# A change to a kernel

A Trainium2 kernel in Tile for eight cores. Each change is traced through the code before it is run; then its result is given, and at the end why.

## The reference

~~~python
import numpy as np
import jax
import jax.numpy as jnp
def _softmax(x, axis=-1):
    return jax.nn.softmax(x, axis=axis)
def _gelu(x):
    return jax.nn.gelu(x, approximate=True)
def _silu(x):
    return jax.nn.silu(x)
def _sigmoid(x):
    return jax.nn.sigmoid(x)
def _layernorm(x, axis=-1, eps=1e-05):
    m = jnp.mean(x, axis=axis, keepdims=True)
    v = jnp.var(x, axis=axis, keepdims=True)
    return (x - m) / jnp.sqrt(v + eps)
def _scatter_add(tgt, idx, src, axis=0):
    return tgt.at[idx].add(src)
def _segment_sum(src, seg, n):
    return jax.ops.segment_sum(src, seg, n)
kernel_name = 'mk_rec_standalone_d1_rec_r8_53cfa7'
def setup_float32(seed: int=0):
    np.random.seed(seed)
    _w = jnp.asarray
    def _rec_inputs():
        import jax
        import jax.numpy as jnp
        _rk = jax.random.key(0)
        r_x = -0.000392918 + 0.999932 * jax.random.normal(jax.random.fold_in(_rk, 1), (2048, 32, 64), jnp.float32)
        return r_x
    r_x = _rec_inputs()
    def _L0_rec_setup():
        import jax, jax.numpy as jnp
        import numpy as np
        BATCH = 1024
        NUM_FIELDS = 32
        EMBED_DIM = 64
        NUM_IX = NUM_FIELDS * (NUM_FIELDS - 1) // 2
        key = jax.random.key(0)
        kx, kk = jax.random.split(key)
        x = jax.random.normal(kx, (BATCH, NUM_FIELDS, EMBED_DIM), dtype=jnp.float32)
        fan = EMBED_DIM + EMBED_DIM
        limit = float(np.sqrt(6.0 / fan))
        kernel = jax.random.uniform(kk, (EMBED_DIM, NUM_IX, EMBED_DIM), dtype=jnp.float32, minval=-limit, maxval=limit)
        return {'x': x, 'kernel': kernel}
    _L0_rec_all = _L0_rec_setup()
    _L0_rec_in = {k: v for k, v in _L0_rec_all.items() if k in ('kernel',)}
    del _L0_rec_all
    return {'r_x': r_x, 'L0_rec_kernel': _L0_rec_in['kernel']}
def reference_float32(r_x, L0_rec_kernel):
    import jax
    import jax.numpy as jnp
    def _L0_rec_ref(x, kernel):
        import jax, jax.numpy as jnp
        import numpy as np
        BATCH = 1024
        NUM_FIELDS = 32
        EMBED_DIM = 64
        NUM_IX = NUM_FIELDS * (NUM_FIELDS - 1) // 2
        num_fields = x.shape[1]
        row, col = np.triu_indices(num_fields, k=1)
        p = x[:, row]
        q = x[:, col]
        out = jnp.einsum('bni,oni,bno->bn', p, kernel, q)
        return out
    y = _L0_rec_ref(r_x, L0_rec_kernel)
    return y
_drawn_inputs = setup_float32
def setup_float32(seed=0):
    import zlib
    import numpy as np
    out = dict(_drawn_inputs(seed))
    spreads = {}
    factors = {}
    for name, (base, spread) in spreads.items():
        noise = np.random.default_rng([zlib.crc32(name.encode()), seed]).standard_normal(out[name].shape)
        drawn = base * np.exp(spread * noise) if base else spread * noise
        out[name] = jnp.asarray(drawn.astype(out[name].dtype))
    for name, factor in factors.items():
        out[name] = (out[name] * factor).astype(out[name].dtype)
    return out
def setup_inputs():
    return {k: jnp.asarray(v).astype(jnp.bfloat16) for k, v in setup_float32(0).items()}
def reference(**inputs):
    out = reference_float32(**{k: v.astype(jnp.float32) for k, v in inputs.items()})
    return jax.tree.map(lambda v: v.astype(jnp.bfloat16), out)
~~~

## The kernel

This version passes the check below.

~~~python
import ml_dtypes
import numpy as np
import concourse.bass as bass
import concourse.tile as tile
from concourse import mybir
from concourse.masks import make_identity
from concourse.replica_groups import get_cc_xor_peer_info
F, E, B = 32, 64, 256
NIX = F * (F - 1) // 2
BF = mybir.dt.bfloat16
FP = mybir.dt.float32
MUL = mybir.AluOpType.mult
ET = mybir.EngineType
CHUNKS = [(13, 12, 14, 15, 11, 10, 9, 8), (3, 2, 1, 0), (5, 4), (7, 6)]
XP = ((0, 8), (8, 12), (12, 14), (14, 16))
HEAD = [[(13, 1), (13, 2)], [(12, 2), (12, 3)], [(12, 1), (14, 1)]]
XD_WAIT = {4: 12000, 8: 8100}
def n0(r):
    return r * (F - 1) - r * (r - 1) // 2
def nof(r, c):
    return n0(r) + c - r - 1
def input_shard_spec():
    return {"r_x": (("core_a", "core_b", "hbm"), None, None)}
class Group:
    def __init__(self, ci):
        self.ci = ci
        self.cells = {}
        self.diag = False
COLS = [sum(61 - 4 * k for k in c) for c in CHUNKS]
def plan_chunk(ci, ks):
    klo, khi = min(ks), max(ks)
    last = ci == len(CHUNKS) - 1
    def group(tiles):
        g = Group(ci)
        for jj, (k, j) in enumerate(tiles):
            for h in range(2):
                g.cells[(h, jj)] = ("p", k, 2 * k + 2 * j + h)
        return g
    head = [[group(t)] for t in HEAD] if ci == 0 else []
    quads, lones, twos, ones = [], [], [], []
    for k in ks[4:] if ci == 0 else ks:
        t = [(k, j) for j in range(1, 16 - k)]
        while len(t) >= 4:
            quads.append([group(t[0:2]), group(t[2:4])])
            t = t[4:]
        if len(t) >= 2:
            twos.append(t[:2])
            t = t[2:]
        ones += t
        if len(twos) == 2:
            lo, hi = sorted(twos)
            twos = []
            quads.append([group([lo[0], hi[0]]), group([lo[1], hi[1]])])
    lones += [group(t) for t in twos]
    ones.sort(key=lambda t: ks.index(t[0]))
    lones += [group(sorted(ones[i:i + 2])) for i in range(0, len(ones), 2)]
    g = Group(ci)
    g.diag = True
    for i, d in enumerate(range(klo // 2, khi // 2 + 1)):
        g.cells[(i // 2, i % 2)] = ("d", d, None)
    lones.insert(0 if last else len(lones), g)
    items = head + quads + [[q] for q in lones]
    groups = [q for it in items for q in it]
    nlo, nhi = n0(2 * klo), n0(2 * khi + 2)
    slots, perm, s = {}, {}, 0
    for g in groups:
        for j in range(2):
            for h in range(2):
                it = g.cells.get((h, j))
                if it is None:
                    continue
                slots[it] = s
                for p in range(2):
                    if it[0] == "p":
                        n = nof(2 * it[1] + p, it[2])
                    else:
                        n = nof(4 * it[1] + 2 * p, 4 * it[1] + 2 * p + 1)
                    perm[(p, (s % 2) * 64 + s // 2)] = n - nlo
                s += 1
    assert s <= 128
    return groups, slots, s, perm, nlo, nhi, items
class Planner:
    PA, PD, AD, AP, DP = 190, 190, 140, 30, 60
    GUARD, WINDOW, GAPS, LONE = 200, 400, (), ()
    def __init__(self, items, free, xa_ready, k_ready, trs, last_direct):
        groups = [g for it in items for g in it]
        for i, g in enumerate(groups):
            g.i = i
        self.items = [[g.i for g in it] for it in items]
        self.cur = []
        self.units, self.unit_of = [], {}
        self.groups, self.xa, self.kr, self.trs, self.xd = groups, dict(xa_ready), k_ready, list(trs), {}
        self.last_direct = last_direct
        self.free = dict(free)
        self.plan = []
        self.tps = [free["pe"], free["pe"]]
        self.tpd = free["pe"]
        self.next = 0
        self.act_q, self.dve_s, self.dve_d, self.red_q = [], [], [], []
        self.dve_hi, self.act_hi, self.pe_hi = [], [], []
        self.left = {}
        for g in groups:
            self.left[g.ci] = self.left.get(g.ci, 0) + 1
        self.mults = dict(self.left)
        self.acc_free = {0: 0.0}
        self.half = None
        self.since = 0
        self.gaps = list(self.GAPS)
        self.gap = self.gaps.pop(0) if self.gaps else 2
        self.end = 0
    def need(self, g):
        t = 0.0
        for it in g.cells.values():
            if it[0] == "p":
                t = max(t, self.xa.get(it[2] // 2, 1e9), self.kr.get(it[1], 0))
            else:
                t = max(t, self.xa.get(2 * it[1], 1e9), self.xa.get(2 * it[1] + 1, 1e9))
        return t
    def partner(self, gi):
        t = 0.0
        for it in self.groups[gi].cells.values():
            t = max(t, self.xa.get(it[1], 1e9) if it[0] == "p" else self.xd.get(it[1], 1e9))
        return t
    def candidates(self):
        c = []
        pe, act, dve = self.free["pe"], self.free["act"], self.free["dve"]
        if self.cur or self.items:
            g = self.groups[self.cur[0] if self.cur else self.items[0][0]]
            t = max(pe, self.need(g))
            if self.tps:
                c.append((max(t, min(self.tps)), 0, "mm_s", None))
            busy = any(n > 0 and self.mults[ci] == 0 for ci, n in self.left.items()) or self.pe_hi
            if self.tpd is not None and not busy and self.next <= self.last_direct and self.since >= self.gap:
                i = self.pick(max(pe, self.tpd))
                if i is not None:
                    t = max(pe, self.tpd, self.need(self.groups[self.items[i][0]]))
                    if not (self.trs and self.trs[0][0] < t + 900) and (not self.tps or min(self.tps) >= t + self.GUARD):
                        c.append((t, 2, "mm_d", i))
        if self.trs and self.tpd is not None:
            c.append((max(pe, self.tpd, self.trs[0][0]), 1, "tr", None))
        if self.pe_hi and (self.tpd is not None):
            c.append((max(pe, self.tpd, self.pe_hi[0][0]), 1, "perm", None))
        for i, (t, g) in enumerate(self.red_q):
            ci = self.groups[g].ci
            if ci in self.acc_free:
                c.append((max(pe, t, self.acc_free[ci]), 3, "red", i))
        if self.act_hi:
            c.append((max(act, self.act_hi[0][0]), 0, "acc", None))
        if self.act_q:
            c.append((max(act, self.act_q[0][0]), 1, "copy", None))
        if self.dve_hi:
            c.append((max(dve, self.dve_hi[0][0]), 0, "hi", None))
        if self.dve_s:
            c.append((max(dve, self.dve_s[0][0], self.partner(self.units[self.dve_s[0][1]][0])), 1, "mul_s", None))
        if self.half is not None:
            c.append((dve, 3, "mul_rest", None))
        if self.dve_d:
            t = max(dve, self.dve_d[0][0], self.partner(self.dve_d[0][1]))
            pair = self.free["pool"] <= t and (self.half is not None or self.ready(t))
            if not pair and self.free["pool"] <= t and self.dve_s and self.dve_s[0][0] < t + self.WINDOW:
                t = max(t, self.dve_s[0][0])
                pair = True
            c.append((t, 0.5 if pair else 2, "mul_d", None))
        return c
    def run(self):
        while True:
            c = [e for e in self.candidates() if e[0] < 1e8]
            if not c:
                assert not self.items and not self.cur and not any(self.left.values())
                return sorted(self.plan, key=lambda e: e[0])
            t, _, op, arg = min(c, key=lambda e: (e[0], e[1], e[3] or 0))
            getattr(self, op)(t, arg)
    def put(self, t, eng, dur, *what):
        self.free[eng] = t + dur
        self.plan.append((t, *what))
        self.end = max(self.end, t + dur)
        return t + dur
    def n(self, g):
        return len(self.groups[g].cells) / 4
    def pick(self, t):
        ci = self.groups[self.cur[0] if self.cur else self.items[0][0]].ci
        same = [i for i, it in enumerate(self.items) if self.groups[it[0]].ci == ci]
        for i in same:
            if len(self.items[i]) == 1 and max(self.need(self.groups[self.items[i][0]]), self.partner(self.items[i][0])) <= t:
                return i
        return same[0] if same else None
    def mm_s(self, t, _):
        if not self.cur:
            self.cur = self.items.pop(0)
            if self.cur[0] in self.LONE and len(self.cur) == 2:
                self.items.insert(0, [self.cur.pop()])
            self.units.append(list(self.cur))
            for i in self.cur:
                self.unit_of[i] = len(self.units) - 1
        g = self.cur.pop(0)
        self.next += 1
        self.tps.remove(min(self.tps))
        self.since += 1
        e = self.put(t, "pe", 270 * self.n(g), "mm1", g, False)
        self.act_q.append((e + self.PA, g))
    def mm_d(self, t, i):
        it = self.items[i]
        g = it.pop(0)
        if not it:
            self.items.pop(i)
        self.next += 1
        self.unit_of[g] = len(self.units)
        self.units.append([g])
        self.tpd = None
        self.since = 0
        self.gap = self.gaps.pop(0) if self.gaps else 2
        e = self.put(t, "pe", 270 * self.n(g), "mm1", g, True)
        self.dve_d.append((e + self.PD, g))
    def tr(self, t, _):
        _, k0, nk = self.trs.pop(0)
        self.tpd = None
        e = self.put(t, "pe", 2 * nk * 70 + 220, "tr", k0, nk)
        self.dve_hi.append((e + self.PD, "xa", k0, nk))
    def perm(self, t, _):
        _, ci = self.pe_hi.pop(0)
        self.tpd = None
        e = self.put(t, "pe", 620, "perm", ci)
        if ci < len(CHUNKS) - 1:
            self.act_hi.append((e + self.PA, ci, "mine"))
        else:
            self.dve_hi.append((e + self.PD, "mine", ci, None))
    def red(self, t, i):
        _, g = self.red_q.pop(i)
        e = self.put(t, "pe", 270 * self.n(g), "red", g)
        ci = self.groups[g].ci
        self.left[ci] -= 1
        if self.left[ci] == 0:
            self.act_hi.append((e + self.PA, ci, "acc"))
    def acc(self, t, _):
        _, ci, kind = self.act_hi.pop(0)
        if kind == "mine":
            e = self.put(t, "act", 172 + COLS[ci] * 2 / 1.4, "mine", ci)
            self.tpd = e + self.AP
            self.put(max(e + 100, self.free["pool"]), "pool", 300, "send", ci)
            return
        e = self.put(t, "act", 530, "acc", ci)
        self.acc_free[ci + 1] = e + self.AP
        self.pe_hi.append((e + self.AP, ci))
    def copy(self, t, _):
        _, g = self.act_q.pop(0)
        e = self.put(t, "act", 172 + 732 * self.n(g), "copy", g)
        self.tps.append(e + self.AP)
        u = self.unit_of[g]
        if self.units[u][-1] == g:
            self.dve_s.append((e + self.AD, u))
    def mul_s(self, t, _):
        u = self.dve_s.pop(0)[1]
        e = self.put(t, "dve", 68 + 534 * sum(self.n(g) for g in self.units[u]), "mult", u, 0)
        self.done(e, u)
    def mul_d(self, t, _):
        if self.free["pool"] <= t:
            self.pool_piece(t)
        g = self.dve_d.pop(0)[1]
        e = self.put(t, "dve", 68 + 1067 * self.n(g), "mult", self.unit_of[g], 0)
        self.done(e, self.unit_of[g])
        self.tpd = e + self.DP
    def pool_piece(self, t):
        if self.half is None:
            r = self.ready(t)
            if not r:
                return
            self.dve_s.remove(r)
            self.half = [r[1], 0]
        u, lo = self.half
        e = self.put(t, "pool", 1160, "pool", u, lo)
        self.half[1] += 1
        if lo + 1 == 2 * len(self.units[u]):
            self.half = None
            self.done(e, u)
    def ready(self, t):
        for r, u in self.dve_s:
            g = self.units[u][0]
            if r <= t and self.partner(g) <= t and self.n(g) == 1 and not self.groups[g].diag:
                return r, u
    def done(self, e, u):
        for g in self.units[u]:
            self.mults[self.groups[g].ci] -= 1
            self.red_q.append((e + self.DP, g))
    def mul_rest(self, t, _):
        (u, lo), self.half = self.half, None
        e = self.put(t, "dve", 68 + 267 * (2 * len(self.units[u]) - lo), "mult", u, lo)
        self.done(max(e, self.free["pool"]), u)
    def hi(self, t, _):
        _, kind, a, b = self.dve_hi.pop(0)
        if kind == "xa":
            e = self.put(t, "dve", 64 + 133 * b, "xa", a, b)
            for k in range(a, a + b):
                self.xa[k] = e + self.DP
            for d in range(a // 8 * 4, a // 8 * 4 + 4) if a in XD_WAIT else ():
                self.xd[d] = e + XD_WAIT[a]
        else:
            e = self.put(t, "dve", 400, "mine", a)
            self.put(max(e + 100, self.free["pool"]), "pool", 300, "send", a)
        self.tpd = e + self.DP
XA0 = {14: 12100, 15: 12100}
KR0 = {13: 11800, 14: 11800, 15: 11800, 12: 12820, 11: 14440, 10: 15500, 9: 16700, 8: 18200, 3: 22300, 2: 25900, 1: 28700, 0: 31750, 5: 37060, 4: 37060, 7: 40540, 6: 40540}
TRS = [(12250, 12, 2), (13620, 8, 4), (19800, 0, 4), (19800, 4, 4)]
FREE = {"pe": 11700, "act": 12000, "dve": 12050, "pool": 13000}
LAST = 8
def best_plan(items):
    p = Planner(items, FREE, XA0, KR0, TRS, sum(len(it) for it in items) - LAST)
    return p.run(), p.units
def kernel(tc, ins, outs):
    nc = tc.nc
    x, kern = ins["r_x"], ins["L0_rec_kernel"]
    out = outs[0]
    plans = [plan_chunk(ci, c) for ci, c in enumerate(CHUNKS)]
    xf = x[:, :, :].rearrange("(t p) f e -> t p (f e)", p=128)
    kap = kern[:, :, :]
    with tc.sbuf_pool(name="const", bufs=1) as cp, tc.sbuf_pool(name="st1", bufs=8) as st1, tc.sbuf_pool(name="st2", bufs=4) as st2, tc.sbuf_pool(name="pr1", bufs=16) as pr1, tc.sbuf_pool(name="pr2", bufs=8) as pr2, tc.sbuf_pool(name="misc", bufs=2) as mp, tc.psum_pool(name="acc", bufs=1) as accp, tc.psum_pool(name="mms", bufs=2) as mms, tc.psum_pool(name="mmd", bufs=1) as mmd:
        xa = cp.tile([128, 16, B], BF, name="xa")
        xd = cp.tile([128, 8, B], BF, name="xd")
        sel = cp.tile([128, 127], BF, name="sel")
        ident = cp.tile([128, 128], BF, name="ident")
        xn = [cp.tile([128, 2, (b - a) * 128], BF, name=f"xn{a}") for a, b in XP]
        make_identity(nc, ident[:])
        nc.vector.memset(sel[:], 0.0)
        nc.vector.memset(sel[:, 63:64], 1.0)
        kts = {}
        def load_x(i, eng):
            a, b = XP[i]
            eng.dma_start(xn[i][:], xf[:, :, a * 128:b * 128].rearrange("t p f -> p t f"))
        def load_k(klo, khi, eng=nc.sync):
            nlo, nhi = n0(2 * klo), n0(2 * khi + 2)
            kt = cp.tile([128, nhi - nlo, E], BF, name=f"kt{klo}")
            for k in range(klo, khi + 1):
                kts[k] = (kt, nlo)
            src = bass.AP(kap.tensor, kap.offset + nlo * E, [[0, 2], [NIX * E, 64], [1, (nhi - nlo) * E]])
            eng.dma_start(kt[:].rearrange("p n e -> p (n e)"), src)
        def kw(r, c, h):
            kt, nlo = kts[r // 2]
            return kt[h * 64:h * 64 + 64, nof(r, c) - nlo, :]
        load_x(3, nc.sync)
        load_k(13, 15)
        load_x(2, nc.sync)
        load_k(12, 12)
        load_x(1, nc.sync)
        for k in (11, 10, 9, 8):
            load_k(k, k)
        load_x(0, nc.sync)
        load_k(3, 3)
        def load_xd(lo):
            a = lo * 8
            nc.sync.dma_start(xd[0:64, a // 2:a // 2 + 4, :], xa[0:64, a:a + 8:2, :])
            nc.sync.dma_start(xd[64:128, a // 2:a // 2 + 4, :], xa[0:64, a + 1:a + 8:2, :])
        perms = [cp.tile([128, 2, p[5] - p[4]], BF, name=f"perm{ci}") for ci, p in enumerate(plans)]
        def load_perm(ci):
            _, _, _, perm, nlo, nhi, _ = plans[ci]
            a = np.zeros((128, 2, nhi - nlo), np.float32)
            for (p, s), n in perm.items():
                a[s, p, n] = 1.0
            t = nc.inline_tensor(a.astype(ml_dtypes.bfloat16).reshape(128, -1), name=f"permt{ci}")
            nc.sync.dma_start(perms[ci][:].rearrange("p a c -> p (a c)"), t[:, :])
        mine = [cp.tile([128, 2, p[5] - p[4]], BF, name=f"mine{ci}") for ci, p in enumerate(plans)]
        every = [cp.tile([128, 8, 2, p[5] - p[4]], BF, name=f"every{ci}") for ci, p in enumerate(plans)]
        def transposes(k0, nk, pool, nm):
            tp = pool.tile([128, nk, B], BF, name=nm)
            i = [j for j, (a, b) in enumerate(XP) if a <= k0 < b][0]
            for k in range(nk):
                o = (k0 - XP[i][0] + k) * 128
                for t in range(2):
                    nc.tensor.transpose(tp[:, k, t * 128:t * 128 + 128], xn[i][:, t, o:o + 128], ident[:])
            return tp
        groups = [g for p in plans for g in p[0]]
        plan, units = best_plan([it for p in plans for it in p[6]])
        where = {g: (u, i) for u, m in enumerate(units) for i, g in enumerate(m)}
        ng = len(groups)
        acc = [accp.tile([128, 2, B], FP, name=f"acc{p}") for p in range(2)]
        started, emitted = set(), {}
        prod, staged, src = {}, {}, {}
        def mm1(gi, direct):
            g = groups[gi]
            pool, nm = (mmd, "tpd") if direct else (mms, "tps")
            tp = pool.tile([128, 2, 2, B], FP, name=nm)
            src[gi] = tp
            for j in range(2):
                for p in range(2):
                    for h in range(2):
                        it = g.cells.get((h, j))
                        if it is None:
                            continue
                        dst = tp[p * 64:p * 64 + 64, h, j, :]
                        if it[0] == "p":
                            _, k, c = it
                            hs = h * 64
                            lhs = kw(2 * k + p, c, h)
                            rhs = xa[hs:hs + 64, c // 2, :]
                        else:
                            kk = 2 * it[1] + p
                            lhs = kw(2 * kk, 2 * kk + 1, 1)
                            rhs = xa[64:128, kk, :]
                        nc.tensor.matmul(dst, lhs, rhs, start=True, stop=True, skip_group_check=True)
        def partner(g):
            if g.diag:
                d = [it[1] for it in g.cells.values()]
                return xd[:, d[0]:d[0] + len(d), :]
            ks = [g.cells[(0, j)][1] for j in range(len(g.cells) // 2)]
            if len(ks) == 1:
                return xa[:, ks[0]:ks[0] + 1, :].to_broadcast([128, 2, B])
            k0, k1 = ks
            ap = xa[:, k0:k0 + 1, :].to_broadcast([128, 2, B]) if k0 == k1 else xa[:, k0:k1 + 1:k1 - k0, :]
            return ap.unsqueeze(1).to_broadcast([128, 2, 2, B])
        def view(g, t, i=0):
            t = t[:, 2 * i:2 * i + 2]
            if g.diag:
                return t.rearrange("p h j b -> p (h j) b")[:, 0:len(g.cells), :]
            if len(g.cells) == 2:
                return t[:, :, 0, :]
            return t
        def buf(d, u, pools, nm):
            if u not in d:
                n = len(units[u])
                d[u] = pools[n - 1].tile([128, 2 * n, 2, B], BF, name=f"{nm}{n}")
            return d[u]
        def stage(gi):
            u, i = where[gi]
            nc.scalar.copy(view(groups[gi], buf(staged, u, (st1, st2), "st"), i), view(groups[gi], src[gi]))
        def mult(u, lo, hi=None, eng=nc.vector):
            g = groups[units[u][0]]
            pr = buf(prod, u, (pr1, pr2), "pr")
            st = staged.get(u, src.get(units[u][0]))
            if g.diag or len(g.cells) < 4:
                return eng.tensor_tensor(view(g, pr), view(g, st), partner(g), op=MUL)
            hi = hi or 2 * len(units[u])
            x = partner(g)[:, 0:1]
            if hi - lo > 1:
                x = x.to_broadcast([128, hi - lo, 2, B])
            return eng.tensor_tensor(pr[:, lo:hi], st[:, lo:hi], x, op=MUL)
        def red(gi):
            g = groups[gi]
            ci = g.ci
            _, slots, ns, _, _, _, _ = plans[ci]
            for j in range(2):
                for h in range(2):
                    it = g.cells.get((h, j))
                    if it is None:
                        continue
                    s = slots[it]
                    q, m = s % 2, s // 2
                    emitted[ci, q] = emitted.get((ci, q), 0) + 1
                    for p in range(2):
                        nc.tensor.matmul(acc[p][q * 64:q * 64 + 64, ci % 2, :], sel[p * 64:p * 64 + 64, 63 - m:127 - m], prod[where[gi][0]][p * 64:p * 64 + 64, 2 * where[gi][1] + h, j, :],
                                         start=(ci, p, q) not in started, stop=emitted[ci, q] == (ns + 1 - q) // 2, skip_group_check=True)
                        started.add((ci, p, q))
        accs = {}
        def acc_out(ci, last):
            a = mp.tile([128, 2, B], BF, name="accs")
            accs[ci] = a
            nc.scalar.copy(a[:, 0, :], acc[0][:, ci % 2, :])
            if last:
                nc.vector.tensor_copy(a[:, 1, :], acc[1][:, ci % 2, :])
            else:
                nc.scalar.copy(a[:, 1, :], acc[1][:, ci % 2, :])
        def perm_mm(ci):
            w = plans[ci][5] - plans[ci][4]
            o = mmd.tile([128, 2, 256], FP, name="tpd")
            for t in range(2):
                for p in range(2):
                    nc.tensor.matmul(o[:, t, 0:w], accs[ci][:, p, t * 128:t * 128 + 128], perms[ci][:, p, :], start=p == 0, stop=p == 1, skip_group_check=True)
            return o[:, :, 0:w]
        def oview(ci, r):
            nlo, nhi = plans[ci][4], plans[ci][5]
            return out[r * B:(r + 1) * B, nlo:nhi].rearrange("(t p) n -> p t n", p=128)
        def send(cc, ci):
            for arm in tc.SwitchCoreId([ET.Pool, ET.SP], n=256):
                rank = arm.logical % 8
                infos = [get_cc_xor_peer_info(arm.logical % 128 ^ rank ^ r, r, node_id_4=arm.node_id_4) for r in range(1, 8)]
                if rank:
                    i = infos[rank - 1]
                    cc.remote_dma(every[ci][:, rank], mine[ci][:], remote_sem=cc.sems[ci], pid=i.peer_pid, routing_id=i.peer_routing_id, dma_engine_mask=i.peer_dma_mask)
                    continue
                nc.sync.dma_start(oview(ci, 0), mine[ci][:])
                cc.wait_inc(cc.sems[ci], sum(bin(i.peer_dma_mask).count("1") for i in infos), acquire=[every[ci][:]])
                nlo, nhi = plans[ci][4], plans[ci][5]
                nc.sync.dma_start(out[B:, nlo:nhi].rearrange("(r p) n -> p r n", p=128), every[ci][:, 1:].rearrange("p r t n -> p (r t) n"))
        with tc.collective(replica_groups=[list(range(8))], shared_outs=[e[:] for e in every], sems=len(CHUNKS)) as cc:
            cc.wait_entry_barrier(synchronizes=[])
            with tc.manual_schedule(engines={ET.PE, ET.Activation, ET.DVE, ET.SP, ET.Pool}):
                warm = mmd.tile([128, 2, 512], FP, name="tpd")
                def dummies(n):
                    for i in range(n):
                        nc.tensor.matmul(warm[0:64, 0, 0:127], sel[:, 0:64], sel[:], start=True, stop=True, skip_group_check=True)
                dummies(17)
                tt = transposes(14, 2, mms, "tps")
                dummies(5)
                nc.vector.tensor_copy(xa[:, 14:16, :], tt[:])
                pend, prev = {}, None
                for _, op, *a in plan:
                    if op == "mm1":
                        mm1(*a)
                    elif op == "copy":
                        stage(a[0])
                    elif op == "mult":
                        prev = mult(*a)
                    elif op == "pool":
                        ins = mult(a[0], a[1], a[1] + 1, nc.gpsimd)
                        if prev is not None:
                            tc.add_manual_dep(ins.ins, prev.ins.name, mybir.DependencyInfo(mybir.DependencyClass.Sync, mybir.DependencyReason.DATA), reason="shared SBUF port")
                    elif op == "send":
                        send(cc, a[0])
                    elif op == "red":
                        red(a[0])
                    elif op == "tr":
                        pend[("x", a[0])] = transposes(a[0], a[1], mmd, "tpd")
                    elif op == "xa":
                        nc.vector.tensor_copy(xa[:, a[0]:a[0] + a[1], :], pend[("x", a[0])][:])
                        if a[0] == 8:
                            load_xd(1)
                            load_perm(0)
                            for k in (2, 1, 0):
                                load_k(k, k)
                        elif a[0] == 4:
                            load_xd(0)
                            load_perm(1)
                            load_k(4, 5)
                            load_k(6, 7)
                            load_perm(2)
                            load_perm(3)
                    elif op == "acc":
                        acc_out(a[0], a[0] == len(CHUNKS) - 1)
                    elif op == "perm":
                        pend[("m", a[0])] = perm_mm(a[0])
                    elif op == "mine":
                        eng = nc.vector.tensor_copy if a[0] == len(CHUNKS) - 1 else nc.scalar.copy
                        eng(mine[a[0]][:], pend[("m", a[0])])
~~~

## The check

Each version is built for the chip and then run in the instruction-level simulator with its race detector on. The run must end, and the outputs must be finite and agree with the reference within bounds. A version can fail by a data race, a semaphore race, a deadlock, NaN or inf, wrong values, a read of memory that it has not written, or a refusal by the build. The simulator fills memory that was never written with NaN and refuses most reads of bytes that still belong to an earlier tile. Tile gives a tile its slot at its first write; tiles of one tag take their slots in the order in which the code first writes them, while other ready work may be reordered; a deadlock over slots is found when the kernel is built.

## Change 1, to the kernel above

~~~diff
--- before.py
+++ after.py
@@ -14,7 +14,6 @@
 CHUNKS = [(13, 12, 14, 15, 11, 10, 9, 8), (3, 2, 1, 0), (5, 4), (7, 6)]
 XP = ((0, 8), (8, 12), (12, 14), (14, 16))
 HEAD = [[(13, 1), (13, 2)], [(12, 2), (12, 3)], [(12, 1), (14, 1)]]
-XD_WAIT = {4: 12000, 8: 8100}
 def n0(r):
     return r * (F - 1) - r * (r - 1) // 2
 def nof(r, c):
@@ -26,7 +25,6 @@
         self.ci = ci
         self.cells = {}
         self.diag = False
-COLS = [sum(61 - 4 * k for k in c) for c in CHUNKS]
 def plan_chunk(ci, ks):
     klo, khi = min(ks), max(ks)
     last = ci == len(CHUNKS) - 1
@@ -79,232 +77,40 @@
                 s += 1
     assert s <= 128
     return groups, slots, s, perm, nlo, nhi, items
-class Planner:
-    PA, PD, AD, AP, DP = 190, 190, 140, 30, 60
-    GUARD, WINDOW, GAPS, LONE = 200, 400, (), ()
-    def __init__(self, items, free, xa_ready, k_ready, trs, last_direct):
-        groups = [g for it in items for g in it]
-        for i, g in enumerate(groups):
-            g.i = i
-        self.items = [[g.i for g in it] for it in items]
-        self.cur = []
-        self.units, self.unit_of = [], {}
-        self.groups, self.xa, self.kr, self.trs, self.xd = groups, dict(xa_ready), k_ready, list(trs), {}
-        self.last_direct = last_direct
-        self.free = dict(free)
-        self.plan = []
-        self.tps = [free["pe"], free["pe"]]
-        self.tpd = free["pe"]
-        self.next = 0
-        self.act_q, self.dve_s, self.dve_d, self.red_q = [], [], [], []
-        self.dve_hi, self.act_hi, self.pe_hi = [], [], []
-        self.left = {}
-        for g in groups:
-            self.left[g.ci] = self.left.get(g.ci, 0) + 1
-        self.mults = dict(self.left)
-        self.acc_free = {0: 0.0}
-        self.half = None
-        self.since = 0
-        self.gaps = list(self.GAPS)
-        self.gap = self.gaps.pop(0) if self.gaps else 2
-        self.end = 0
-    def need(self, g):
-        t = 0.0
-        for it in g.cells.values():
-            if it[0] == "p":
-                t = max(t, self.xa.get(it[2] // 2, 1e9), self.kr.get(it[1], 0))
-            else:
-                t = max(t, self.xa.get(2 * it[1], 1e9), self.xa.get(2 * it[1] + 1, 1e9))
-        return t
-    def partner(self, gi):
-        t = 0.0
-        for it in self.groups[gi].cells.values():
-            t = max(t, self.xa.get(it[1], 1e9) if it[0] == "p" else self.xd.get(it[1], 1e9))
-        return t
-    def candidates(self):
-        c = []
-        pe, act, dve = self.free["pe"], self.free["act"], self.free["dve"]
-        if self.cur or self.items:
-            g = self.groups[self.cur[0] if self.cur else self.items[0][0]]
-            t = max(pe, self.need(g))
-            if self.tps:
-                c.append((max(t, min(self.tps)), 0, "mm_s", None))
-            busy = any(n > 0 and self.mults[ci] == 0 for ci, n in self.left.items()) or self.pe_hi
-            if self.tpd is not None and not busy and self.next <= self.last_direct and self.since >= self.gap:
-                i = self.pick(max(pe, self.tpd))
-                if i is not None:
-                    t = max(pe, self.tpd, self.need(self.groups[self.items[i][0]]))
-                    if not (self.trs and self.trs[0][0] < t + 900) and (not self.tps or min(self.tps) >= t + self.GUARD):
-                        c.append((t, 2, "mm_d", i))
-        if self.trs and self.tpd is not None:
-            c.append((max(pe, self.tpd, self.trs[0][0]), 1, "tr", None))
-        if self.pe_hi and (self.tpd is not None):
-            c.append((max(pe, self.tpd, self.pe_hi[0][0]), 1, "perm", None))
-        for i, (t, g) in enumerate(self.red_q):
-            ci = self.groups[g].ci
-            if ci in self.acc_free:
-                c.append((max(pe, t, self.acc_free[ci]), 3, "red", i))
-        if self.act_hi:
-            c.append((max(act, self.act_hi[0][0]), 0, "acc", None))
-        if self.act_q:
-            c.append((max(act, self.act_q[0][0]), 1, "copy", None))
-        if self.dve_hi:
-            c.append((max(dve, self.dve_hi[0][0]), 0, "hi", None))
-        if self.dve_s:
-            c.append((max(dve, self.dve_s[0][0], self.partner(self.units[self.dve_s[0][1]][0])), 1, "mul_s", None))
-        if self.half is not None:
-            c.append((dve, 3, "mul_rest", None))
-        if self.dve_d:
-            t = max(dve, self.dve_d[0][0], self.partner(self.dve_d[0][1]))
-            pair = self.free["pool"] <= t and (self.half is not None or self.ready(t))
-            if not pair and self.free["pool"] <= t and self.dve_s and self.dve_s[0][0] < t + self.WINDOW:
-                t = max(t, self.dve_s[0][0])
-                pair = True
-            c.append((t, 0.5 if pair else 2, "mul_d", None))
-        return c
-    def run(self):
-        while True:
-            c = [e for e in self.candidates() if e[0] < 1e8]
-            if not c:
-                assert not self.items and not self.cur and not any(self.left.values())
-                return sorted(self.plan, key=lambda e: e[0])
-            t, _, op, arg = min(c, key=lambda e: (e[0], e[1], e[3] or 0))
-            getattr(self, op)(t, arg)
-    def put(self, t, eng, dur, *what):
-        self.free[eng] = t + dur
-        self.plan.append((t, *what))
-        self.end = max(self.end, t + dur)
-        return t + dur
-    def n(self, g):
-        return len(self.groups[g].cells) / 4
-    def pick(self, t):
-        ci = self.groups[self.cur[0] if self.cur else self.items[0][0]].ci
-        same = [i for i, it in enumerate(self.items) if self.groups[it[0]].ci == ci]
-        for i in same:
-            if len(self.items[i]) == 1 and max(self.need(self.groups[self.items[i][0]]), self.partner(self.items[i][0])) <= t:
-                return i
-        return same[0] if same else None
-    def mm_s(self, t, _):
-        if not self.cur:
-            self.cur = self.items.pop(0)
-            if self.cur[0] in self.LONE and len(self.cur) == 2:
-                self.items.insert(0, [self.cur.pop()])
-            self.units.append(list(self.cur))
-            for i in self.cur:
-                self.unit_of[i] = len(self.units) - 1
-        g = self.cur.pop(0)
-        self.next += 1
-        self.tps.remove(min(self.tps))
-        self.since += 1
-        e = self.put(t, "pe", 270 * self.n(g), "mm1", g, False)
-        self.act_q.append((e + self.PA, g))
-    def mm_d(self, t, i):
-        it = self.items[i]
-        g = it.pop(0)
-        if not it:
-            self.items.pop(i)
-        self.next += 1
-        self.unit_of[g] = len(self.units)
-        self.units.append([g])
-        self.tpd = None
-        self.since = 0
-        self.gap = self.gaps.pop(0) if self.gaps else 2
-        e = self.put(t, "pe", 270 * self.n(g), "mm1", g, True)
-        self.dve_d.append((e + self.PD, g))
-    def tr(self, t, _):
-        _, k0, nk = self.trs.pop(0)
-        self.tpd = None
-        e = self.put(t, "pe", 2 * nk * 70 + 220, "tr", k0, nk)
-        self.dve_hi.append((e + self.PD, "xa", k0, nk))
-    def perm(self, t, _):
-        _, ci = self.pe_hi.pop(0)
-        self.tpd = None
-        e = self.put(t, "pe", 620, "perm", ci)
-        if ci < len(CHUNKS) - 1:
-            self.act_hi.append((e + self.PA, ci, "mine"))
+UNITS = """
+0 1 34+37 28 5 4 13 17 20 8 21 49+48 24 26+22 31 32 19 15+18 16 46 41 14 27 6 47 40 2 59+61 53 54 30 44 38 50
+51+52 35+33 36 62 55 45+43 63 56+58 57 11+12 60 64 3 23+25 39 9+10 29 42 7
+"""
+ORDER = """
+m0 t12 k12 c0 m1 x0 c1 t8 m2 k8 c2 m3 x1 M4 m6 p26 c3 c6 r0 m8 x5 x46 M5 c8 m7 r3 p9 c7 x4 x23 m11 M13 r1 m12
+r4 c11 m9 p9 x6 t0 c12 r13 c9 x52 m14 c14 x26 k0 x43 r8 r5 m10 c10 t4 m20 k4 r7 c20 M17 m18 c18 x21 m15 p49 x7
+c15 r11 x49 M21 m26 r12 c26 m25 c25 r14 r10 r2 m22 p8 x10 M24 r6 r9 x17 c22 m23 a0 p8 x12 c23 b0 m29 x13 o0
+x47 M31 m28 r24 c29 p50 m30 r18 r23 c28 r17 x14 m42 c30 M19 c42 m34 r21 x3 m39 r22 c34 r28 p50 x16 M16 c39 m36
+c36 r15 x51 x30 m32 c32 r31 p36 r42 x18 M41 m37 x48 m38 p36 x20 c37 r19 x15 c38 r26 M27 m47 p2 x22 c47 r20 m35
+c35 x32 r32 M40 m43 p2 r36 c43 m51 x25 r30 c51 r27 M54 x2 m33 x29 r29 x24 r39 M53 m46 r38 r34 c33 r16 x28 c46
+m52 M44 x35 r41 m45 r25 c52 m62 p34 c45 c62 r37 r33 r40 x31 r35 x34 x19 M50 a1 m48 m49 r51 r54 c48 p39 x33 r52
+r44 b1 c49 x37 o1 x39 m61 r46 m59 r53 M55 c61 r47 r43 m56 x11 c59 r49 r45 r50 r48 m58 c56 a2 p27 x38 M57 m60
+c58 x27 r55 p41 r61 c60 x42 r59 m64 b2 r62 c64 m63 x41 r57 r58 c63 r56 x44 x45 x40 o2 r60 r64 r63 a3 b3 o3
+"""
+TR = {12: 2, 8: 4, 0: 4, 4: 4}
+def schedule():
+    units = [[int(g) for g in u.split("+")] for u in UNITS.split()]
+    pooled, ops = {}, []
+    for w in ORDER.split():
+        op, a = w[0], int(w[1:])
+        if op in "mM":
+            ops.append(("mm1", a, op == "M"))
+        elif op == "p":
+            ops.append(("pool", a, pooled.get(a, 0)))
+            pooled[a] = pooled.get(a, 0) + 1
+        elif op == "x":
+            ops.append(("mult", a, pooled.get(a, 0)))
+        elif op == "o":
+            ops += [("mine", a), ("send", a)]
         else:
-            self.dve_hi.append((e + self.PD, "mine", ci, None))
-    def red(self, t, i):
-        _, g = self.red_q.pop(i)
-        e = self.put(t, "pe", 270 * self.n(g), "red", g)
-        ci = self.groups[g].ci
-        self.left[ci] -= 1
-        if self.left[ci] == 0:
-            self.act_hi.append((e + self.PA, ci, "acc"))
-    def acc(self, t, _):
-        _, ci, kind = self.act_hi.pop(0)
-        if kind == "mine":
-            e = self.put(t, "act", 172 + COLS[ci] * 2 / 1.4, "mine", ci)
-            self.tpd = e + self.AP
-            self.put(max(e + 100, self.free["pool"]), "pool", 300, "send", ci)
-            return
-        e = self.put(t, "act", 530, "acc", ci)
-        self.acc_free[ci + 1] = e + self.AP
-        self.pe_hi.append((e + self.AP, ci))
-    def copy(self, t, _):
-        _, g = self.act_q.pop(0)
-        e = self.put(t, "act", 172 + 732 * self.n(g), "copy", g)
-        self.tps.append(e + self.AP)
-        u = self.unit_of[g]
-        if self.units[u][-1] == g:
-            self.dve_s.append((e + self.AD, u))
-    def mul_s(self, t, _):
-        u = self.dve_s.pop(0)[1]
-        e = self.put(t, "dve", 68 + 534 * sum(self.n(g) for g in self.units[u]), "mult", u, 0)
-        self.done(e, u)
-    def mul_d(self, t, _):
-        if self.free["pool"] <= t:
-            self.pool_piece(t)
-        g = self.dve_d.pop(0)[1]
-        e = self.put(t, "dve", 68 + 1067 * self.n(g), "mult", self.unit_of[g], 0)
-        self.done(e, self.unit_of[g])
-        self.tpd = e + self.DP
-    def pool_piece(self, t):
-        if self.half is None:
-            r = self.ready(t)
-            if not r:
-                return
-            self.dve_s.remove(r)
-            self.half = [r[1], 0]
-        u, lo = self.half
-        e = self.put(t, "pool", 1160, "pool", u, lo)
-        self.half[1] += 1
-        if lo + 1 == 2 * len(self.units[u]):
-            self.half = None
-            self.done(e, u)
-    def ready(self, t):
-        for r, u in self.dve_s:
-            g = self.units[u][0]
-            if r <= t and self.partner(g) <= t and self.n(g) == 1 and not self.groups[g].diag:
-                return r, u
-    def done(self, e, u):
-        for g in self.units[u]:
-            self.mults[self.groups[g].ci] -= 1
-            self.red_q.append((e + self.DP, g))
-    def mul_rest(self, t, _):
-        (u, lo), self.half = self.half, None
-        e = self.put(t, "dve", 68 + 267 * (2 * len(self.units[u]) - lo), "mult", u, lo)
-        self.done(max(e, self.free["pool"]), u)
-    def hi(self, t, _):
-        _, kind, a, b = self.dve_hi.pop(0)
-        if kind == "xa":
-            e = self.put(t, "dve", 64 + 133 * b, "xa", a, b)
-            for k in range(a, a + b):
-                self.xa[k] = e + self.DP
-            for d in range(a // 8 * 4, a // 8 * 4 + 4) if a in XD_WAIT else ():
-                self.xd[d] = e + XD_WAIT[a]
-        else:
-            e = self.put(t, "dve", 400, "mine", a)
-            self.put(max(e + 100, self.free["pool"]), "pool", 300, "send", a)
-        self.tpd = e + self.DP
-XA0 = {14: 12100, 15: 12100}
-KR0 = {13: 11800, 14: 11800, 15: 11800, 12: 12820, 11: 14440, 10: 15500, 9: 16700, 8: 18200, 3: 22300, 2: 25900, 1: 28700, 0: 31750, 5: 37060, 4: 37060, 7: 40540, 6: 40540}
-TRS = [(12250, 12, 2), (13620, 8, 4), (19800, 0, 4), (19800, 4, 4)]
-FREE = {"pe": 11700, "act": 12000, "dve": 12050, "pool": 13000}
-LAST = 8
-def best_plan(items):
-    p = Planner(items, FREE, XA0, KR0, TRS, sum(len(it) for it in items) - LAST)
-    return p.run(), p.units
+            name = {"c": "copy", "r": "red", "a": "acc", "b": "perm", "t": "tr", "k": "xa"}[op]
+            ops.append((name, a, TR[a]) if op in "tk" else (name, a))
+    return ops, units
 def kernel(tc, ins, outs):
     nc = tc.nc
     x, kern = ins["r_x"], ins["L0_rec_kernel"]
@@ -367,7 +173,7 @@
                     nc.tensor.transpose(tp[:, k, t * 128:t * 128 + 128], xn[i][:, t, o:o + 128], ident[:])
             return tp
         groups = [g for p in plans for g in p[0]]
-        plan, units = best_plan([it for p in plans for it in p[6]])
+        plan, units = schedule()
         where = {g: (u, i) for u, m in enumerate(units) for i, g in enumerate(m)}
         ng = len(groups)
         acc = [accp.tile([128, 2, B], FP, name=f"acc{p}") for p in range(2)]
~~~

### Trace

1. The hunks in order.
 - Hunk 1 deletes `XD_WAIT`, a table of planner times.
 - Hunk 2 deletes `COLS`, a table of column counts that the planner used.
 - Hunk 3 deletes `Planner`, `XA0`, `KR0`, `TRS`, `FREE`, `LAST` and `best_plan`. It adds the strings `UNITS` and `ORDER`, the dict `TR` and `schedule()`. Through the plan these decide the order of writes to the tags `tps` and `tpd`, the units of `st1/st2/pr1/pr2`, the reductions into `acc`, the DMAs into `xd`, `perms` and late `kt` tiles, and the sends.
 - Hunk 4 replaces `plan, units = best_plan(...)` by `plan, units = schedule()`. No later line of `kernel` is in the diff.

2. Do the deleted names have other users? `COLS` was read in `Planner.acc`, `XD_WAIT` in `Planner.hi`, `g.i` inside `Planner`, and the remaining constants in `best_plan`. `kernel` uses `where`, built from `units`, in place of `g.i`. No name is left dangling, so Python does not raise a NameError here.

3. Does the parsing produce sensible units? The first line of `UNITS` gives 0:[0], 1:[1], 2:[34,37], 3:[28], 4:[5], 5:[4] and on to 33:[50]; the second starts at 34:[51,52] and ends at 52:[7]. `where` therefore maps group 0 to (0,0), group 37 to (2,1) and group 7 to (52,0). Every word of `ORDER` is one letter and digits, so `int(w[1:])` succeeds. Every `t` and `k` word has number 12, 8, 0 or 4, all keys of `TR`.

4. Does `ORDER`, taken as intended, respect the single `tpd` slot? Its start is `t12 k12`, `t8 k8`, `M4 ... x5` (unit 5 is [4]), `M5 ... x4` (unit 4 is [5]), `M13 ... x6`, `t0 ... k0`, `t4 ... k4`, `M17 ... x7`. A middle stretch is `M24 ... x12`, `b0 ... o0`, `M31 ... x14`. The end is `M55 ... x38`, `M57 ... x42`, `b2 ... o2`, `b3 o3`. Each reader stands before the next `tpd` writer. As an intended order the string shows no slot cycle on this tag.

5. Are the pooled pieces consistent? `p26` appears once before `x26`, which gives `("pool", 26, 0)` and `("mult", 26, 1)`; together they cover rows 0 and 1 of group 2. `p9` appears twice, with lo 0 and 1, and covers all of unit 9 before `r8`. `p49` appears once and `x49` takes rows 1 to 3 of [9,10]. These are coherent as intended operations.

6. What is the shape of an operation handed to the consumer? The old planner stored `self.plan.append((t, *what))`, so its first operation was a tuple like `(time, "mm1", 0, False)`. The new lines are `ops.append(("mm1", a, op == "M"))`, `ops.append(("pool", a, pooled.get(a, 0)))`, `ops.append(("mult", a, pooled.get(a, 0)))`, `ops += [("mine", a), ("send", a)]` and the last `ops.append((name, a, TR[a]) if op in "tk" else (name, a))`. None has a leading time.

7. How does the consumer unpack it? The loop, outside every hunk, is `for _, op, *a in plan:`.
 - First trip, `m0`: the tuple is `("mm1", 0, False)`, so `_ = "mm1"`, `op = 0`, `a = [False]`.
 - Second trip, `t12`: `("tr", 12, 2)` gives `op = 12`, `a = [2]`.
 - `c0`: `("copy", 0)` gives `op = 0`, `a = []`. Two elements suffice, so unpacking does not raise.
 - Middle trip, `p9`: `("pool", 9, 0)` gives `op = 9`.
 - Last trip, from `o3`: `("send", 3)` gives `op = 3`, `a = []`.

8. Does any branch take an integer? The chain tests `op == "mm1"`, `"copy"`, `"mult"`, `"pool"`, `"send"`, `"red"`, `"tr"`, `"xa"`, `"acc"`, `"perm"` and `"mine"`. An int equals none of these strings and the chain has no `else`. Every trip falls through silently. `schedule()` does not wrap or number the list before `return ops, units`, so nothing restores the missing first field.

9. What is still emitted? The identity and `sel` memsets, the initial loads (`xn`, and `kt` for 13..15, 12, 11..8 and 3), the entry barrier, `dummies(17)`, the transposes of blocks 14 and 15, `dummies(5)`, and the copy into `xa[:, 14:16, :]`. All operands here are unchanged: TensorE writes PSUM, VectorE reads `tt` from PSUM and writes SBUF. The dummies read `sel` after its memsets in code order. No read of unwritten bytes appears in this remainder.

10. What is gone? No `mm1`, `stage`, `mult`, `red`, `acc_out`, `perm_mm` or `mine` copy runs. `send` is never called, so each `remote_dma`, the `wait_inc(cc.sems[ci], ...)`, and both writes to `out` disappear together: `oview(ci, 0)` from `mine`, and `out[B:, nlo:nhi]` from `every`. The waits vanish with their increments on every core, so this removal leaves no core waiting on a missing `cc.sems` increment. The loads of `xd` and `perms`, and the remaining `kt` loads, were also inside the loop and vanish with their readers.

11. Does something else write `out`? The only uses of `out` are those two DMA destinations inside `send`. No memset or initial copy touches it. All 2048 x 496 elements keep the fill of memory that was never written, which in this simulator is NaN. The output test demands finite values, so it meets NaN everywhere.

12. Could the build stop first? `tc.collective` is given `shared_outs=[e[:] for e in every]` and four semaphores, and now nothing writes `every` or uses the semaphores. `acc`, `xd`, `perms` and `mine` are likewise never written. Whether the builder rejects a shared tile without any access, or an unused collective semaphore, is not in the printed lines. The printed lines contain no refusal, and the Trainium skill does not say.

13. Is a space problem possible? The deleted operations only remove tiles (`st`, `pr`, `accs`, many `tps` and `tpd` uses); nothing grows.

14. Weighing. The new order itself looks coherent on the `tpd` uses and pooled pieces that were traced. The fault is the mismatch between tuples without a time and the unchanged `for _, op, *a in plan:`. It is certain on every schedule: the whole plan is skipped and `out` is never written. The forecast is NaN in the output. A builder refusal over the unused shared tiles is the main alternative; wrong finite values would need an output buffer that is not filled with NaN.

Verdict before the run: it produces NaN or inf (chance of passing: 2 in 100).

### Result

The version gave wrong values.

~~~text
AssertionError: relative error 1.000000e+00 > 2e-2
assert 1.0 < 0.02
~~~

## Trying a fix

Steps 6 to 8 found it: tuples without a time meet `for _, op, *a in plan:`, so `op` is a number and no branch runs. The relative error 1.000000e+00 fits an `out` left unwritten, read likely as zeros, not NaN. The consumer must take the name first.

~~~diff
--- before.py
+++ after.py
@@ -297,5 +297,5 @@
                 nc.vector.tensor_copy(xa[:, 14:16, :], tt[:])
                 pend, prev = {}, None
-                for _, op, *a in plan:
+                for op, *a in plan:
                     if op == "mm1":
                         mm1(*a)
~~~

Every tuple now reaches its branch. The risk is a fault in `ORDER` so far hidden. All 53 units are multiplied, and `a0`, `a1`, `a2` and `a3` follow 15, 28, 12 and 10 reductions, with none of a later chunk earlier. The blocks of `xa` checked are copied before use. Slots of `st1` and `pr1` were not counted trip by trip, which leaves a small doubt. Chance of passing: 93 in 100.

The patched version passed the check.

The pass confirms that the plan, once it reaches its branches, gives right values without a race or deadlock in the simulator; the patched version was not run on a chip. It does not show what an unwritten `out` holds, which the try rightly calls only likely. The patch cures the fault, adds no order and gives up nothing of the change. A time in each tuple of `schedule()` would also do.

## Why change 1 failed

The deciding rule is Python's star unpacking, and it comes from the code: the first field of a tuple goes to the first name, whatever it means, and two fields are enough, so nothing is raised. The old kernel had the same loop line, protected by `self.plan.append((t, *what))`, which put a time first. A chip would be harmed too: by the code, the failing program contains no instruction that writes `out`.

The trace in hindsight. Steps 6 to 10 reached the real cause; the forecast failed at step 11. "All 2048 x 496 elements keep the fill of memory that was never written, which in this simulator is NaN" applied the fill rule to an external output tensor without showing that the rule covers it. The message shows a finite error, so the output was not NaN.

The printed kernel could have shown the weak point. No instruction reads `out`, so nothing inside the kernel could bring an unwritten value into a computation, and only the buffer's initial content decided between NaN and finite wrong values. That content is not in the printed code. Step 14 named the alternative of a fill other than NaN but ranked it too low.

Step 12's open question is settled by the first run: the build accepted the unused `every` tiles and semaphores. The unit indices of step 3 and the pool pieces of step 5 recount correctly, and the pass of the patched version bears out step 4's reading of the order.

To carry over. When a generated schedule is replaced by a stored one, compare the new tuples field by field with the loop that unpacks them, especially where an if-chain without `else` drops unknown names. If nothing then writes the output, do not assume that its initial content is NaN.
